# A change to a kernel

A Trainium2 kernel in raw Bass for eight cores. Each change is traced through the code before it is run; then its result is given, and at the end why.

## The inputs

From the reference program:

~~~python
kernel_name = 'mk_prb_d1_jaxref_1024_9348d3'
~~~

The reference program's inputs, by name, type and shape, before any split over the cores:

~~~text
L0_attn_h_t: float32 [8, 2048, 1024]
L0_attn_W_DQ: float32 [1024, 32]
L0_attn_b_DQ: float32 [32]
L0_attn_W_UQ: float32 [32, 1024]
L0_attn_b_UQ: float32 [1024]
L0_attn_W_DKV: float32 [1024, 32]
L0_attn_b_DKV: float32 [32]
L0_attn_W_UK: float32 [32, 1024]
L0_attn_b_UK: float32 [1024]
L0_attn_W_UV: float32 [32, 1024]
L0_attn_b_UV: float32 [1024]
L0_attn_W_QR: float32 [32, 256]
L0_attn_b_QR: float32 [256]
L0_attn_W_KR: float32 [1024, 32]
L0_attn_b_KR: float32 [32]
L0_attn_W_O: float32 [1024, 1024]
L0_attn_b_O: float32 [1024]
L0_ffn_router_w: float32 [8, 1024]
L0_ffn_router_b: float32 [8]
L0_ffn_temperature: float32 [1]
L0_ffn_wg: float32 [8, 1024, 2048]
L0_ffn_wp: float32 [8, 1024, 2048]
L0_ffn_wo: float32 [8, 2048, 1024]
~~~

## The kernel

This version passes the check below. Parts that the changes do not touch are left out, as marked.

~~~python
import math
import contextlib
import numpy as np
import ml_dtypes
import concourse.bass as bass
import concourse.mybir as mybir
F32 = mybir.dt.float32
BF16 = mybir.dt.bfloat16
F16 = mybir.dt.float16
I32 = mybir.dt.int32
AF = mybir.ActivationFunctionType
ALU = mybir.AluOpType
AX = mybir.AxisListType
D = 1024
# ... lines 15 to 22 left out
CAP = 544
# ... lines 24 to 32 left out
SEM_NAMES = (["qc", "qk", "qwo", "qc2", "xw", "xs", "yi", "wt", "wl", "sc", "as"]
             + ["x%d" % i for i in range(XSLOTS)]
             + ["al%d" % i for i in range(4)] + ["yg%d" % i for i in range(5)]
             + ["w%d" % i for i in range(NW)]
             + ["t_pre", "t_tr", "t_pj", "t_tm", "t_q", "t_s", "t_pv", "t_uz", "t_gt", "t_wp",
# ... lines 38 to 44 stand in the diff
GPOS = {"A1": 0, "A2": 1, "P1": 2, "P2": 3, "A3": 4, "P3": 5, "A4": 6}
# ... lines 46 to 52 stand in the diff
        for nm, o in GPOS.items():
            if n % GLEN == o:
                out.append((nm, n // GLEN))
    if n == A5POS:
        out.append(("A5", 0))
    if n == RKPOS:
        out.append(("RK", 0))
    if n == LSPOS:
        out.append(("LS", 0))
    return out
V_TILES = [0, 2, 4, 6, 8, 10, 12, 13, 14, 15]
def copied(i):
# ... lines 65 to 71 stand in the diff
    if e % 2 == 0 or ft not in YFT:
        return []
    i = 4 * (e // 2) + 2 * YFT.index(ft)
    return [i, i + 1]
def plan():
    where, before, last, order = {}, {}, {}, [0, 1, 2, 3]
    def use(u, allowed):
        k = [x for x in order if x in allowed][0]
        order.remove(k)
# ... lines 81 to 118 stand in the diff
    if k == "Q":
        return "v_q", i + 1
# ... lines 121 to 127 stand in the diff
        return "v_g", 10 * i + 8
    if k == "P3":
        return "s_g", 4 * i + 4
    if k == "RK":
        return "v_t", 27
    if k == "LS":
        return "v_ls", 3
    if k == "W":
# ... lines 136 to 138 left out
    if k == "X":
        return "v_x", 5 * i + use[2] + 1
    if k == "G":
        return "s_relu", 16 * i + use[2] + 1
    if k == "P":
        return "v_h", 16 * i + use[2] + 1
    return "v_ea", 5 * i + use[2] + 1
def build_nc(T):
    NT = T // 128
    NB = T // 512
    WHERE, BEFORE = plan()
# ... lines 150 to 152 left out
    dw = {}
    for nm, shp in [("wo_attn", [H * DK, D]), ("wg", [E, D, FF]), ("wp", [E, D, FF]), ("wexp", [E, FF, D]),
                    ("pw", [33, 4 * D]), ("pq", [33, H * DHR]), ("bo", [D]), ("pk", [128, KF])]:
        dw[nm] = nc.dram_tensor(nm, shp, F32, kind="ExternalInput").ap()
    dw["pb"] = nc.dram_tensor("pb", [128, 512], BF16, kind="ExternalInput").ap()
# ... lines 158 to 161 left out
    with contextlib.ExitStack() as stack:
        en = stack.enter_context
        S = {}
# ... lines 165 to 181 left out
        ]:
            S[nm] = en(nc.sbuf_tensor("s_" + nm, shp, dt)).ap()
        pb = en(nc.psum_tensor("psum8", [128, 4096], F32)).ap()
# ... lines 185 to 187 left out
        ring = S["ring"]
# ... lines 189 to 197 left out
        hT = S["moe"][:, 0:16 * CAP].rearrange("p (f t) -> p f t", f=16)
        xsb = S["moe"][:, 16 * CAP:16 * CAP + 5 * D].rearrange("p (j d) -> p j d", j=5)
        yg = [S["yg"][:, j, :] for j in range(4)]
        yg.append(S["moe"][:, 16 * CAP + 5 * D:16 * CAP + 7 * D].bitcast(F32))
        WO = ring[:, 8:10, :].rearrange("p a (c d) -> p (a c) d", d=D)
# ... lines 203 to 237 left out
        def bank(b, w=512):
            return pb[:, b * 512: b * 512 + w]
        def bankb(b, w=1024):
            return pbf[:, b * 1024: b * 1024 + w]
        def slot(k):
            return pb[:, k * 1024:(k + 1) * 1024]
        @block.sync
        def _(q):
# ... lines 246 to 249 left out
            q.dma_start(out=S["cb"], in_=dw["pb"]).then_inc(m["qc"], 16)
            q.dma_start(out=S["cf"], in_=dw["pk"][:, 0:KW]).then_inc(m["qc2"], 16)
            q.dma_start(out=wst, in_=dw["pk"][:, KW:KF].rearrange("p (k w) -> p k w", k=3)).then_inc(m["qc2"], 16)
            for i in range(2, XSLOTS):
                load_x(i)
            for i in range(NT):
                q.wait_ge(m["p_r"], i + 1)
                q.dma_start(out=dy[i * 128:(i + 1) * 128, :], in_=xin[:, i % XSLOTS, :]).then_inc(m["yi"], 16)
                q.dma_start(out=dxn[i * 128:(i + 1) * 128, :], in_=xn[:, i, :]).then_inc(m["xw"], 16)
                if i + XSLOTS < NT:
                    q.wait_ge(m["yi"], 16 * (i + 1))
                    load_x(i + XSLOTS)
            q.wait_ge(m["v_wt"], 3)
            q.dma_start(out=dwt.rearrange("(i p) e -> p i e", p=128), in_=gexv).then_inc(m["wt"], 16)
            for b in range(NB):
                q.wait_ge(m["sc"], 80 * (2 * b + 1))
                for k in range(4):
                    i = 4 * b + k
                    q.dma_start(out=yg[k], in_=dy[i * 128:(i + 1) * 128, :]).then_inc(m["al%d" % k], 16)
                for k in range(4):
                    i = 4 * b + k
                    q.wait_ge(m["v_y"], i + 1)
                    q.dma_start(out=dy[i * 128:(i + 1) * 128, :], in_=yg[k]).then_inc(m["as"], 16)
            q.wait_ge(m["yi"], 16 * NT)
# ... lines 274 to 277 left out
            with q.If(bad > 0):
# ... lines 279 to 286 left out
                for b in range(E * 4):
# ... lines 288 to 291 left out
                    for j in range(4):
                        n = 4 * b + j
                        q.wait_ge(m["r_so"], n + 1)
                        q.dma_start(out=dor2[n * 128:(n + 1) * 128, :], in_=S["yg"][:, 0, :]).then_inc(m["r_st"], 16)
# ... lines 296 to 303 left out
        def _(g):
            g.memset(warm, 0.0).then_inc(m["p_wm"], 1)
            g.dma_start(out=pre[0:33, 0:4096], in_=dw["pw"]).then_inc(m["qk"], 16)
            g.dma_start(out=S["c0"], in_=dw["bo"].rearrange("(o d) -> o d", o=1)).then_inc(m["qk"], 16)
            g.dma_start(out=S["Gt"][64:97, :, 32:64], in_=dw["pq"].rearrange("p (h c) -> p h c", h=8)).then_inc(m["qk"], 16)
            def load_w(e, i):
                w = NW * e + i
                dst = ring[:, w % NW, :]
                if i < 8:
                    hf, gp, ch = i // 4, (i % 4) // 2, i % 2
                    if e >= 1:
                        g.wait_ge(m["t_p" if gp else "t_g"], 16 * (e - 1) + 8 * hf + 8)
                    src = dw["wp" if gp else "wg"][e, :, hf * 1024:(hf + 1) * 1024]
                    g.dma_start(out=dst.rearrange("p (c f) -> p c f", c=4),
                                in_=src.rearrange("(p c) f -> p c f", c=8)[:, 4 * ch:4 * ch + 4, :]).then_inc(m["w%d" % i], 16)
                else:
                    k = i - 8
                    if e >= 1:
                        if k < 3:
                            g.wait_ge(m["t_wf"], 3 * (e - 1) + k + 1)
                        else:
                            g.wait_ge(m["t_o"], 5 * e)
                    src = dw["wexp"][e, k * 512:(k + 1) * 512, :]
                    g.dma_start(out=dst.rearrange("p (f d) -> p f d", f=4),
                                in_=src.rearrange("(f p) d -> p f d", p=128)).then_inc(m["w%d" % i], 16)
# ... lines 329 to 335 left out
                                         ).then_inc(m["xs"], 16)
            def gather_y(e):
                if e >= 1:
# ... lines 339 to 359 stand in the diff
                                     bounds_check=T - 1, oob_is_err=False).then_inc(m["sc"], 16)
            for i in range(NT):
                g.wait_ge(m["s_xn"], i + 1)
                g.tensor_scalar(xin[:, i % XSLOTS, :], xin[:, i % XSLOTS, :], S["rsd"][:, i, 1:2], S["nmr"][:, i:i + 1],
                                ALU.mult, ALU.add).then_inc(m["p_r"], 1)
# ... lines 365 to 367 left out
                if i == 12:
                    g.wait_ge(m["x3"], 32)
                    load_w(0, 0)
                    load_w(0, 1)
            g.wait_ge(m["w0"], 16)
# ... lines 373 to 382 stand in the diff
            g.tensor_tensor(oev.rearrange("p (k i) e -> p k i e", k=2),
                            S["oh"].rearrange("p k (i e) -> p k i e", e=8),
                            S["tok"].unsqueeze(1).broadcast_to([128, 2, NT, 8]), ALU.mult).then_inc(m["p_mv"], 1)
            g.wait_ge(m["p_mv"], 2)
            g.wait_ge(m["v_g"], 40)
            g.tensor_tensor(obv[:, 0:NT, :].rearrange("p j (e a) -> p j e a", a=5),
                            oev[:, 0:NT, :].unsqueeze(3).broadcast_to([128, NT, 8, 5]),
                            oa[:, 0:NT, :].unsqueeze(2).broadcast_to([128, NT, 8, 5]), ALU.mult).then_inc(m["p_mv"], 1)
# ... lines 391 to 406 stand in the diff
                if e >= 1:
                    gather_y(e)
# ... lines 409 to 416 stand in the diff
            g.wait_ge(m["v_fl"], 1)
            bad = g.value_load(S["fl"][0:1, 1:2])
            with g.If(bad > 0):
# ... lines 420 to 425 left out
                for b in range(E * 4):
                    e = b // 4
                    for k in range(4):
                        if b >= 1 or k >= 1:
                            g.wait_ge(m["r_vh"], 16 * b + 4 * k)
                        for i, nm in ((0, "wg"), (1, "wp")):
                            g.dma_start(out=rwc[:, i, :].rearrange("p (c f) -> p c f", c=8),
                                        in_=dw[nm][e, :, k * 512:(k + 1) * 512].rearrange("(p c) f -> p c f", c=8)
# ... lines 434 to 436 left out
                    for k in range(4):
                        g.dma_start(out=rwc[:, 2 + k, :].rearrange("p (f d) -> p f d", f=4),
                                    in_=dw["wexp"][e, k * 512:(k + 1) * 512, :].rearrange("(f p) d -> p f d", p=128)
                                    ).then_inc(m["r_wo"], 16)
                g.wait_ge(m["r_st"], 16 * E * 16)
                for i in range(NT):
# ... lines 443 to 449 left out
                    g.tensor_scalar(rgx[:, 0, :], rgx[:, 0, :], S["rsd"][:, i, 1:2], S["nmr"][:, i:i + 1],
                                    ALU.mult, ALU.add).then_inc(m["r_pr"], 1)
        @block.tensor
        def _(t):
# ... lines 454 to 477 left out
            def project(B):
# ... lines 479 to 485 left out
                else:
                    t.wait_ge(m["s_pj"], 2 * B)
# ... lines 488 to 492 left out
            def token_major(B):
                t.wait_ge(m["v_rt"], B + 1)
                t.wait_ge(m["s_pj"], 2 * B + 1)
# ... lines 496 to 508 left out
            for i in range(NT):
                t.wait_ge(m["s_xn"], i + 1)
# ... lines 511 to 536 left out
            def take(use):
                b = BEFORE[use]
                if b is not None:
                    sem, n = freed(b)
                    t.wait_ge(m[sem], n)
                elif WHERE[use] == 0:
                    t.wait_ge(m["v_tr"], copied(NT - 1)[0])
                    t.wait_ge(m["s_tr"], copied(NT - 1)[1])
                elif WHERE[use] == 1:
                    t.wait_ge(m["v_tm"], 2 * NB)
                elif WHERE[use] == 2:
                    t.wait_ge(m["v_pre"], 6)
                return WHERE[use]
            def q_proj(u):
                k = take(("Q", u))
                qb, gg = u // 2, u % 2
                if u == 0:
                    t.wait_ge(m["s_pj"], 2 * NB)
                for p in range(2):
                    h = 4 * gg + 2 * p
                    mm = t.matmul(pb[:, k * 1024 + p * 512:k * 1024 + (p + 1) * 512],
                                  S["Gt"][64:97, h:h + 2, :].rearrange("p h c -> p (h c)"),
                                  S["P96"][64:97, qb * 512:(qb + 1) * 512], start=True, stop=True)
                mm.then_inc(m["t_q"], 1)
            def scores(u, kt, p):
                n2 = 2 * (16 * u + kt) + p
                k = take(("S", n2))
                if kt == 0 and p == 0:
                    t.wait_ge(m["v_q"], u + 1)
                t.matmul(bank(2 * k), S["P96"][0:64, kt * 128:(kt + 1) * 128], S["qt"][0:64, u % 2, p, :],
                         start=True, stop=True)
                t.matmul(bank(2 * k + 1), S["kk2"][64:128, kt * 128:(kt + 1) * 128], S["qt"][64:128, u % 2, p, :],
                         start=True, stop=True).then_inc(m["t_s"], 1)
            def values(u, kt):
                n = 16 * u + kt
                t.wait_ge(m["s_ex"], 2 * n + 2)
                if kt == 0:
                    take(("U", u))
                    if u == 0:
                        t.wait_ge(m["v_tm"], 2 * NB)
                for b, w in ((6, S["ckt"][:, kt, :]), (7, S["onesb"][:, 0:32])):
                    for j in range(4):
                        mm = t.matmul(pb[32 * j:32 * j + 32, b * 512:(b + 1) * 512], w,
                                      S["Eb"][:, (2 * n + j // 2) % 4, (j % 2) * 512:(j % 2 + 1) * 512],
                                      start=(kt == 0), stop=(kt == 15))
                mm.then_inc(m["t_pv"], 1)
            def out_proj(i):
                k = take(("Y", i))
                t.wait_ge(m["v_un"], 2 * (i // 4) + 2)
# ... lines 586 to 592 left out
            def out_weights(i):
                k = take(("W", i))
                t.wait_ge(m["qwo"], 16)
                for dh in range(2):
                    if i < 2:
                        for h4 in range(4):
                            h = 4 * i + h4
                            mm = t.matmul(pb[32 * h4:32 * h4 + 32, (2 * k + dh) * 512:(2 * k + dh + 1) * 512],
                                          wuvT[:, h, 0:32], WO[:, h, dh * 512:(dh + 1) * 512], start=True, stop=True)
                    else:
                        for h in range(H):
                            mm = t.matmul(pb[0:1, (2 * k + dh) * 512:(2 * k + dh + 1) * 512], wuvT[:, h, 32:33],
                                          WO[:, h, dh * 512:(dh + 1) * 512], start=(h == 0), stop=(h == H - 1))
                mm.then_inc(m["t_wp"], 1)
            def gating(n2):
                for nm, it in gate_steps(n2):
# ... lines 609 to 613 left out
                    if nm == "P2":
                        k = take((nm, it))
# ... lines 616 to 619 left out
                    if nm == "P3":
                        k = take((nm, it))
# ... lines 622 to 625 left out
                    if nm == "RK":
                        k = take((nm, it))
# ... lines 628 to 635 left out
                    if nm == "LS":
                        k = take((nm, it))
# ... lines 638 to 642 left out
                                t.wait_ge(m["v_ob"], 2)
                            mm = t.matmul(pb[:, k * 1024:k * 1024 + 40], obh[:, :, j], obv[:, j, :],
                                          start=(j == 0), stop=(j == 2 * NT - 1))
# ... lines 646 to 662 stand in the diff
                    t.wait_ge(m["xs"], 5 * 16 * (e + 1))
                r = 128 if j < 4 else 32
                for c in range(8):
                    mm = t.transpose(bankb(2 * k)[:, c * 128:c * 128 + r], xsb[0:r, j, c:D:8], S["eyeb"][0:r, 0:r])
                mm.then_inc(m["t_x"], 1)
            def up(e, ft, i, nm, sem):
                k = take((nm, e, ft))
                for c in range(8):
                    wi = 4 * (ft // 8) + 2 * i + c // 4
                    if ft % 8 == 0 and c % 4 == 0:
                        t.wait_ge(m["w%d" % wi], 16 * (e + 1))
                    wt = ring[:, wi, :].rearrange("p (c f) -> p c f", c=4)
                    for th in range(2):
# ... lines 676 to 728 stand in the diff
            with t.If(bad > 0):
                for b in range(E * 4):
# ... lines 731 to 738 left out
                    for ft in range(16):
# ... lines 740 to 744 left out
                        for i, sem in ((0, "r_tg"), (1, "r_tp")):
                            wt = rwc[:, i, :].rearrange("p (c f) -> p c f", c=8)
                            for c in range(8):
                                mm = t.matmul(bank(i), wt[:, c, (ft % 4) * 128:(ft % 4 + 1) * 128], S["xT"][:, c, 0:512],
# ... lines 749 to 752 left out
                    for j in range(4):
# ... lines 754 to 756 left out
                        for f in range(16):
                            wt = rwc[:, 2 + f // 4, :].rearrange("p (f d) -> p f d", f=4)
                            for dh in range(2):
                                mm = t.matmul(bank(2 + dh), hT[:, f, j * 128:(j + 1) * 128],
                                              wt[:, f % 4, dh * 512:(dh + 1) * 512], start=(f == 0), stop=(f == 15))
# ... lines 762 to 801 left out
        def _(v):
# ... lines 803 to 825 left out
            def temperature():
# ... lines 827 to 830 left out
                v.tensor_scalar(S["rbB"], S["cf"][:, KR:KR + 8], tp[:, 2:3], None, ALU.mult).then_inc(m["v_t"], 1)
# ... lines 832 to 841 left out
            def norm(i):
                v.wait_ge(m["s_sd"], i + 1)
# ... lines 844 to 846 left out
                v.scalar_tensor_tensor(S["nmr"][:, i:i + 1], S["mv"][:, i, 0:1], -1.0, S["rsd"][:, i, 0:1],
                                       ALU.mult, ALU.mult).then_inc(m["v_nm"], 1)
# ... lines 849 to 889 left out
            def d1(it):
                v.wait_ge(m["v_g"], 10 * it)
                v.reduce_max(gs[:, :, 0:1], lav, axis=AX.X).then_inc(m["v_g"], 1)
                v.wait_ge(m["v_g"], 10 * it + 1)
                v.tensor_tensor(lav, lav, gs[:, :, 0:1].broadcast_to([128, NT, 8]), ALU.subtract).then_inc(m["v_g"], 1)
            def top2():
                n = [3]
                def after(k=None):
                    v.wait_ge(m["v_t"], n[0] if k is None else k)
# ... lines 899 to 904 left out
                v.wait_ge(m["s_g"], 13)
# ... lines 906 to 942 left out
            def ranks_of(k):
# ... lines 944 to 946 left out
                v.tensor_tensor(gexv, oh1, rk, ALU.mult).then_inc(m["v_g"], 1)
                v.tensor_tensor(lav, oh2, rk, ALU.mult).then_inc(m["v_g"], 1)
                v.tensor_copy(S["rk"], pb[:, o:o + 128]).then_inc(m["v_t"], 1)
                v.reduce_max(gs[0:1, 0, 7:8], pb[0:1, o + 512:o + 520], axis=AX.X).then_inc(m["v_t"], 1)
                r, a = S["rab"][:, 0], S["rab"][:, 1]
                v.wait_ge(m["v_g"], 32)
                v.reduce_sum(r[:, 0, :].unsqueeze(2), gexv, axis=AX.X).then_inc(m["v_g"], 1)
                v.reduce_sum(r[:, 1, :].unsqueeze(2), lav, axis=AX.X).then_inc(m["v_g"], 1)
# ... lines 955 to 958 left out
                for q in range(3):
                    v.wait_ge(m["v_g"], 35 + q)
                    v.scalar_tensor_tensor(a, r, 128.0 * (q + 2), a, ALU.is_ge, ALU.add).then_inc(m["v_g"], 1)
                v.wait_ge(m["v_g"], 38)
                rb = S["rb16"]
                v.scalar_tensor_tensor(rb.rearrange("p (k i) -> p k i", k=2), a, -128.0, r, ALU.mult, ALU.add
# ... lines 965 to 974 left out
                v.tensor_tensor(obv[:, NT:2 * NT, :].rearrange("p j (e a) -> p j e a", a=5),
                                oev[:, NT:2 * NT, :].unsqueeze(3).broadcast_to([128, NT, 8, 5]),
                                oa[:, NT:2 * NT, :].unsqueeze(2).broadcast_to([128, NT, 8, 5]), ALU.mult
                                ).then_inc(m["v_ob"], 1)
            def lists_of(k):
                o = k * 1024
                v.wait_ge(m["t_gt"], 11)
                v.tensor_scalar(S["lst"], pb[:, o:o + 40], -1.0, 0.0, ALU.add, ALU.max).then_inc(m["v_ls"], 1)
            def scatter_lists(k):
                o = k * 1024
                v.tensor_scalar(S["lz"], pb[:, o:o + 40], 0.0, float(2 * T), ALU.is_equal, ALU.mult).then_inc(m["v_ls"], 1)
                v.wait_ge(m["v_ls"], 2)
                v.scalar_tensor_tensor(S["lsts"], pb[:, o:o + 40], -1.0, S["lz"], ALU.add, ALU.add).then_inc(m["v_ls"], 1)
            def weight_rows():
                for k, (oh, dst) in enumerate(((oh1, gexv), (oh2, lav))):
                    v.tensor_tensor(dst, oh, S["w12"][:, k, :].unsqueeze(2).broadcast_to([128, NT, 8]), ALU.mult
                                    ).then_inc(m["v_wt"], 1)
                v.wait_ge(m["v_wt"], 2)
                v.tensor_tensor(gexv, gexv, lav, ALU.add).then_inc(m["v_wt"], 1)
# ... lines 994 to 1021 stand in the diff
                v.tensor_tensor(yg[i % 4], yg[i % 4], slot(WHERE[("Y", i)]), ALU.add).then_inc(m["v_y"], 1)
            def gating(n2):
                for nm, it in gate_steps(n2):
                    if nm == "A1":
                        v.wait_ge(m["s_g"], 4 * it + 1)
                        v.reduce_sum(gs[:, :, 1:2], gexv, axis=AX.X).then_inc(m["v_g"], 1)
                    if nm == "A2":
                        v.wait_ge(m["s_g"], 4 * it + 2)
# ... lines 1030 to 1032 left out
                        v.reduce_max(cs[:, 0, :], laT, axis=AX.X).then_inc(m["v_g"], 1)
                    if nm == "P1":
                        o = WHERE[(nm, it)] * 1024
                        v.wait_ge(m["t_gt"], 3 * it + 1)
                        v.reduce_max(gs[0:8, 0, 3:4], pb[0:8, o:o + 128], axis=AX.X).then_inc(m["v_g"], 1)
                        v.wait_ge(m["v_g"], 10 * it + 6)
                        v.tensor_scalar(cs[0:8, 1, :], S["eyef"][0:8, 0:8], gs[0:8, 0, 3:4], None, ALU.mult
                                        ).then_inc(m["v_g"], 1)
                    if nm == "P2":
                        o = WHERE[(nm, it)] * 1024
# ... lines 1043 to 1045 left out
                    if nm == "A3":
                        v.wait_ge(m["s_g"], 4 * it + 3)
                        v.reduce_sum(cs[:, 2, :], gexT, axis=AX.X).then_inc(m["v_g"], 1)
                    if nm == "A4":
                        v.wait_ge(m["s_g"], 4 * it + 4)
# ... lines 1051 to 1056 left out
                    if nm == "RK":
                        ranks_of(WHERE[(nm, it)])
                    if nm == "LS":
                        lists_of(WHERE[(nm, it)])
            def weights(i):
                k = WHERE[("W", i)]
                v.wait_ge(m["t_wp"], i + 1)
                if i < 2:
                    v.tensor_copy(S["wpr"][:, i, :], slot(k)).then_inc(m["v_pre"], 1)
                else:
                    v.wait_ge(m["qk"], 3 * 16)
                    for dh in range(2):
                        v.tensor_tensor(S["c0"][:, dh * 512:(dh + 1) * 512], bank(2 * k + dh)[0:1, :],
                                        S["c0"][:, dh * 512:(dh + 1) * 512], ALU.add).then_inc(m["v_pre"], 1)
# ... lines 1071 to 1082 stand in the diff
                v.wait_ge(m["t_x"], 5 * e + j + 1)
                v.tensor_copy(S["xT"][:, :, j * 128:j * 128 + r], bankb(2 * k).rearrange("p (c t) -> p c t", c=8)[:, :, 0:r]
                              ).then_inc(m["v_x"], 1)
            def range_sums():
                v.reduce_max(cs[:, 0, 0:1], S["zst"][:, 0:8], axis=AX.X).then_inc(m["v_zf"], 1)
                v.tensor_reduce(cs[:, 0, 1:2], S["zst"][:, 8:16], axis=AX.X, op=ALU.min).then_inc(m["v_zf"], 1)
# ... lines 1089 to 1092 left out
                v.tensor_tensor(cs[:, 0, 3:4], cs[:, 0, 0:1], cs[:, 0, 2:3], ALU.add).then_inc(m["v_zf"], 1)
            def set_flag():
# ... lines 1095 to 1097 left out
                v.tensor_tensor(gs[0:1, 0, 5:6], gs[0:1, 0, 6:7], bank(6)[0:1, 0:1], ALU.add).then_inc(m["v_fl2"], 1)
                v.wait_ge(m["v_fl2"], 3)
                v.tensor_scalar(S["fl"][0:1, 1:2], gs[0:1, 0, 5:6], 1.0, None, ALU.min).then_inc(m["v_fl"], 1)
            for j in range(5):
                evac_rows(0, j)
            weight_rows()
            for e in range(E):
                for ft in range(16):
                    k = WHERE[("P", e, ft)]
                    n = 16 * e + ft
                    v.wait_ge(m["s_relu"], n + 1)
                    v.wait_ge(m["t_p"], n + 1)
                    v.tensor_tensor(hT[:, ft, :].rearrange("p (a b) -> p a b", a=2),
# ... lines 1111 to 1131 stand in the diff
            with v.If(bad > 0):
                v.wait_ge(m["sc"], 80 * E)
                v.memset(rzr, 0.0).then_inc(m["r_sl"], 1)
                v.memset(rrl, 1.0).then_inc(m["r_sl"], 1)
                v.tensor_tensor(gk, S["rk"].rearrange("p (i e) -> p i e", e=8),
                                S["ec"][:, 2:3, :].broadcast_to([128, NT, 8]), ALU.add).then_inc(m["r_sl"], 1)
                v.wait_ge(m["r_sl"], 3)
                v.tensor_tensor(gexv, oh1, gk, ALU.mult).then_inc(m["r_sl"], 1)
                v.tensor_tensor(lav, oh2, gk, ALU.mult).then_inc(m["r_sl"], 1)
                v.wait_ge(m["r_sl"], 5)
                v.reduce_sum(gs[:, :, 0:1], gexv, axis=AX.X).then_inc(m["r_sl"], 1)
                v.reduce_sum(gs[:, :, 1:2], lav, axis=AX.X).then_inc(m["r_sl"], 1)
                v.wait_ge(m["r_sl"], 7)
                v.tensor_copy(rsl.rearrange("p k i -> p i k"), gs[:, :, 0:2]).then_inc(m["r_sl"], 1)
                for b in range(E * 4):
# ... lines 1147 to 1150 left out
                    for ft in range(16):
# ... lines 1152 to 1154 left out
                        v.tensor_tensor(hT[:, ft, 0:512], S["rl"][:, 0, 0:512], bank(1), ALU.mult).then_inc(m["r_vh"], 1)
                for i in range(NT):
                    for h in range(H):
# ... lines 1158 to 1162 left out
                        v.reduce_max(rst[:, 0:1], pb[:, 0:T], axis=AX.X).then_inc(m["r_vz"], 1)
                        v.wait_ge(m["r_vz"], 2 * n + 1)
                        v.tensor_scalar(rst[:, 1:2], rst[:, 0:1], -SC, None, ALU.mult).then_inc(m["r_vm"], 1)
# ... lines 1166 to 1187 left out
                    v.tensor_tensor(xt, xt, pb[:, 4 * 512:6 * 512], ALU.add).then_inc(m["r_vy"], 1)
        @block.scalar
        def _(s):
            def sqrt(i):
# ... lines 1192 to 1194 left out
                s.activation(out=S["rsd"][:, i, 1:2], in_=S["mv"][:, i, 1:2], func=AF.Sqrt, bias=S["epsc"]
                             ).then_inc(m["s_sd"], 1)
            def evac_pj(B):
# ... lines 1198 to 1200 left out
                s.activation(out=S["P96"][0:96, B * 512:(B + 1) * 512], in_=pb[0:96, 2 * 512:3 * 512],
                             func=AF.Identity, bias=S["bcat"]).then_inc(m["s_pj"], 1)
                s.activation(out=S["kk2"][64:128, B * 512:(B + 1) * 512], in_=pb[0:64, 2 * 512:3 * 512],
                             func=AF.Identity, bias=S["bcat"][0:64, :]).then_inc(m["s_pj"], 1)
            def evac_x(i):
# ... lines 1206 to 1210 left out
                s.activation(out=xbk[B % 2][:, :, j * 128:(j + 1) * 128],
                             in_=bankb(o).rearrange("p (c t) -> p c t", c=8), func=AF.Copy).then_inc(m["s_tr"], 1)
            sqrt(0)
            for i in range(NT + 4):
                if i + 1 < NT:
                    sqrt(i + 1)
                if i < NT:
                    s.wait_ge(m["v_nm"], 2 * i + 2)
                    s.activation(out=xn[:, i, :], in_=xin[:, i % XSLOTS, :], func=AF.Identity, bias=S["nmr"][:, i:i + 1],
                                 scale=S["rsd"][:, i, 0:1]).then_inc(m["s_xn"], 1)
# ... lines 1221 to 1226 left out
            def exp(n2):
                s.wait_ge(m["t_s"], n2 + 1)
                if n2 == 0:
                    s.wait_ge(m["t_tm"], NB)
                s.activation(out=S["Eb"][:, n2 % 4, :], in_=slot(WHERE[("S", n2)]), func=AF.Exp, scale=SC
                             ).then_inc(m["s_ex"], 1)
            def gating(n2):
                for nm, it in gate_steps(n2):
                    if nm == "A1":
                        s.wait_ge(m["v_g"], 10 * it + 2)
                        s.activation(out=S["gex"], in_=S["la"], func=AF.Exp).then_inc(m["s_g"], 1)
                    if nm == "A2":
                        s.wait_ge(m["v_g"], 10 * it + 3)
                        s.activation(out=gs[:, :, 2:3].squeeze(2), in_=gs[:, :, 1:2].squeeze(2), func=AF.Ln
                                     ).then_inc(m["s_g"], 1)
                    if nm == "A3":
                        s.wait_ge(m["v_g"], 10 * it + 8)
                        s.activation(out=S["gex"], in_=S["la"], func=AF.Exp).then_inc(m["s_g"], 1)
                    if nm == "A4":
                        o = WHERE[("P3", it)] * 1024
                        s.wait_ge(m["t_gt"], 3 * it + 3)
                        s.activation(out=cs[:, 3, :], in_=pb[:, o:o + 8], func=AF.Ln).then_inc(m["s_g"], 1)
# ... lines 1249 to 1259 stand in the diff
                    s.wait_ge(m["t_g"], n + 1)
                    if n >= 2:
                        s.wait_ge(m["v_h"], n - 1)
# ... lines 1263 to 1271 stand in the diff
                s.wait_ge(m["r_sl"], 8)
                for i in range(NT):
                    s.wait_ge(m["r_x"], 16 * (i + 1))
# ... lines 1275 to 1278 left out
                for b in range(E * 4):
                    for ft in range(16):
# ... lines 1281 to 1284 left out
                        s.activation(out=S["rl"][:, 0, 0:512], in_=bank(0), func=AF.Relu).then_inc(m["r_sr"], 1)
                    for j in range(4):
# ... lines 1287 to 1290 left out
                        s.activation(out=S["yg"][:, 0, :], in_=pb[:, 2 * 512:4 * 512], func=AF.Copy).then_inc(m["r_so"], 1)
# ... lines 1292 to 1296 left out
def make_in_map(x_core, inputs):
    f32 = np.float32
    mm = {"x": np.ascontiguousarray(np.asarray(x_core, f32))}
    key = {
        "wo_attn": "L0_attn_W_O", "bo": "L0_attn_b_O",
# ... lines 1302 to 1304 left out
        mm[k] = np.ascontiguousarray(np.asarray(inputs[src], f32))
# ... lines 1306 to 1338 left out
~~~

## The check

Each version is built for the chip and then run in the instruction-level simulator with its race detector on. The run must end, and the outputs must be finite and agree with the reference within bounds. A version can fail by a data race, a semaphore race, a deadlock, NaN or inf, wrong values, a read of memory that it has not written, or a refusal by the build. The simulator fills memory that was never written with NaN and refuses most reads of bytes that still belong to an earlier tile.

## Change 1, to the kernel above

~~~diff
--- before.py
+++ after.py
@@ -38,7 +38,7 @@
                 "t_x", "t_g", "t_p", "t_o", "t_wf", "t_y",
                 "v_pre", "v_st", "v_nm", "v_tr", "v_tm", "v_q", "v_uz", "v_rz", "v_un", "v_g", "v_t",
                 "v_h", "v_x", "v_ea", "v_y", "v_wt",  "v_zf", "v_wc", "v_rt", "v_ob", "v_ls", "p_mv", "p_wm", "v_tk", "s_tr", "v_fl", "v_fl2", "t_zf",
-                "s_sd", "s_xn", "s_pj", "s_ex", "s_g", "s_relu", "p_r"]
+                "s_sd", "s_xn", "s_pj", "s_ex", "s_g", "s_relu", "s_uz", "v_e4", "p_r"]
              + ["r_z", "r_x", "r_xn", "r_sc", "r_sl", "r_xs", "r_w", "r_wo", "r_tx", "r_vx", "r_tg", "r_tp", "r_sr", "r_vh",
                 "r_to", "r_so", "r_st", "r_tq", "r_vq", "r_ts", "r_vm", "r_se", "r_te", "r_ve", "r_tu", "r_vz",
                 "r_vu", "r_tn", "r_vn", "r_ty", "r_g", "r_pr", "r_vc", "r_vy", "r_y"])
@@ -46,7 +46,7 @@
 GLEN = 7
 A5POS = 3 * GLEN
 RKPOS = A5POS + 10
-LSPOS = RKPOS + 1
+LSPOS = RKPOS + 9
 def gate_steps(n):
     out = []
     if n < 3 * GLEN:
@@ -65,7 +65,15 @@
     nv = len([x for x in V_TILES if x <= i])
     return nv, i + 1 - nv
 UNIT_OF = {_e: _e + 1 for _e in range(7)}
+K1 = 10
+JORD = (0, 4, 1, 2, 3)
+XAT = ((0,), (1, 2), (3,), (4,), ())
+WFT = (7, 8, 9)
 YFT = (5, 6)
+def key_tiles(e):
+    if e not in UNIT_OF:
+        return []
+    return list(range(K1 if e == 0 else 0, 16))
 def next_unit(e):
     return UNIT_OF.get(e + 1)
 def projected(e, ft):
@@ -81,38 +89,41 @@
         order.append(k)
         where[u], before[u], last[k] = k, last.get(k), u
     use(("Q", 0), (0, 1, 2))
-    use(("U", 0), (3,))
-    for kt in range(16):
-        for n2 in (2 * kt, 2 * kt + 1):
+    for n in range(16 + K1):
+        if n % 16 == 0:
+            use(("U", n // 16), (3,))
+        for n2 in (2 * n, 2 * n + 1):
             use(("S", n2), (0, 1, 2))
             for nm, it in gate_steps(n2):
                 if nm[0] == "P" or nm in ("RK", "LS"):
                     use((nm, it), (0, 1, 2))
-    for x in (("LS", 0), ("Q", 1)):
-        use(x, (0, 1, 2))
+        if n == 8:
+            use(("Q", 1), (0, 1, 2))
     for j in range(5):
         use(("X", 0, j), (0, 1, 2))
     for e in range(E):
         u = UNIT_OF.get(e)
-        if u is not None:
+        kts = key_tiles(e)
+        if u is not None and e >= 1:
             use(("U", u), (3,))
         for ft in range(16):
             use(("G", e, ft), (0, 1) if u is not None else (0, 1, 2))
-            if u is not None:
-                use(("S", 32 * u + 2 * ft), (2,))
+            if ft < len(kts):
+                use(("S", 32 * u + 2 * kts[ft]), (2,))
             use(("P", e, ft), (0, 1) if u is not None else (0, 1, 2))
-            if u is not None:
-                use(("S", 32 * u + 2 * ft + 1), (2,))
-            if e == 0 and ft in (1, 2, 3):
-                use(("W", ft - 1), (0, 1))
+            if ft < len(kts):
+                use(("S", 32 * u + 2 * kts[ft] + 1), (2,))
+            if e == 0 and ft in WFT:
+                use(("W", WFT.index(ft)), (0, 1))
             for i in projected(e, ft):
                 use(("Y", i), (0, 1))
-        for j in range(5):
-            use(("O", e, j), (0, 1, 2))
-            if j == 1 and next_unit(e) is not None:
+        for q in range(5):
+            use(("O", e, q), (0, 1, 2))
+            if q == 1 and next_unit(e) is not None:
                 use(("Q", next_unit(e)), (0, 1, 2))
             if e + 1 < E:
-                use(("X", e + 1, j), (0, 1, 2))
+                for j in XAT[q]:
+                    use(("X", e + 1, j), (0, 1, 2, 3) if q >= 1 else (0, 1, 2))
     return where, before
 def freed(use):
     k, i = use[0], use[1]
@@ -121,7 +132,7 @@
     if k == "S":
         return "s_ex", i + 1
     if k == "U":
-        return "v_uz", 2 * i + 2
+        return ("v_uz", 2 * i) if i >= 1 else ("s_uz", 2)
     if k == "P1":
         return "v_g", 10 * i + 6
     if k == "P2":
@@ -339,21 +350,22 @@
                     g.wait_ge(m["sc"], 80 * e)
                 if e % 2 == 1:
                     g.wait_ge(m["as"], 64 * (e // 2 + 1))
-                for j in range(5):
+                for j in JORD:
                     r = 128 if j < 4 else 32
                     off = bass.IndirectOffsetOnAxis(ap=S["lst"][0:r, 5 * e + j:5 * e + j + 1], axis=0)
                     g.indirect_dma_start(out=S["wl"][0:r, e % 2, j, :], out_offset=None, in_=dwt, in_offset=off
                                          ).then_inc(m["wl"], 16)
-                for j in range(5):
+                for j in JORD:
                     r = 128 if j < 4 else 32
                     off = bass.IndirectOffsetOnAxis(ap=S["lst"][0:r, 5 * e + j:5 * e + j + 1], axis=0)
                     g.indirect_dma_start(out=yg[j][0:r, :], out_offset=None, in_=dy, in_offset=off
                                          ).then_inc(m["yg%d" % j], 16)
-            def scatter_y(e, j):
-                if j == 0:
-                    for q in range(5):
-                        g.wait_ge(m["yg%d" % q], 16 * (e + 1))
-                g.wait_ge(m["v_ea"], 5 * e + j + 1)
+            def scatter_y(e, q):
+                if q == 0:
+                    for j in range(5):
+                        g.wait_ge(m["yg%d" % j], 16 * (e + 1))
+                g.wait_ge(m["v_ea"], 5 * e + q + 1)
+                j = JORD[q]
                 r = 128 if j < 4 else 32
                 off = bass.IndirectOffsetOnAxis(ap=S["lsts"][0:r, 5 * e + j:5 * e + j + 1], axis=0)
                 g.indirect_dma_start(out=dy, out_offset=off, in_=yg[j][0:r, :], in_offset=None,
@@ -373,10 +385,6 @@
             load_w(0, 2)
             g.wait_ge(m["w1"], 16)
             load_w(0, 3)
-            g.wait_ge(m["yi"], 16 * NT)
-            g.dma_start(out=WO, in_=dw["wo_attn"].rearrange("(c p) d -> p c d", p=128)).then_inc(m["qwo"], 16)
-            load_w(0, 4)
-            load_w(0, 5)
             g.wait_ge(m["t_pj"], NB)
             g.wait_ge(m["v_tk"], 1)
             g.wait_ge(m["v_t"], 18)
@@ -391,16 +399,20 @@
             g.wait_ge(m["xw"], NT * 16)
             g.wait_ge(m["v_ls"], 1)
             gather_x(0)
+            g.wait_ge(m["yi"], 16 * NT)
+            load_w(0, 4)
+            load_w(0, 5)
+            g.dma_start(out=WO, in_=dw["wo_attn"].rearrange("(c p) d -> p c d", p=128)).then_inc(m["qwo"], 16)
             load_w(0, 6)
             load_w(0, 7)
             load_w(0, 10)
             load_w(0, 11)
+            g.wait_ge(m["t_wp"], 3)
+            load_w(0, 8)
+            load_w(0, 9)
             g.wait_ge(m["wt"], 16)
             g.wait_ge(m["v_ls"], 3)
-            g.wait_ge(m["t_wp"], 3)
             gather_y(0)
-            load_w(0, 8)
-            load_w(0, 9)
             for e in range(E):
                 if e + 1 < E:
                     gather_x(e + 1)
@@ -409,8 +421,8 @@
                 if e + 1 < E:
                     for i in range(8):
                         load_w(e + 1, i)
-                for j in range(5):
-                    scatter_y(e, j)
+                for q in range(5):
+                    scatter_y(e, q)
                 if e + 1 < E:
                     for i in range(8, NW):
                         load_w(e + 1, i)
@@ -646,17 +658,17 @@
                         mm.then_inc(m["t_gt"], 1)
             q_proj(0)
             keep_busy(5, 7)
-            for kt in range(16):
+            for n in range(16 + K1):
                 for p in range(2):
-                    scores(0, kt, p)
-                    if kt == 0:
+                    scores(n // 16, n % 16, p)
+                    if n == 0:
                         keep_busy(3, 7)
-                    gating(2 * kt + p)
-                if kt > 0:
-                    values(0, kt - 1)
-            values(0, 15)
-            gating(LSPOS)
-            q_proj(1)
+                    gating(2 * n + p)
+                if n == 8:
+                    q_proj(1)
+                if n > 0:
+                    values((n - 1) // 16, (n - 1) % 16)
+            values(1, K1 - 1)
             def x_tile(e, j):
                 k = take(("X", e, j))
                 if j == 0:
@@ -676,53 +688,68 @@
                         mm = t.matmul(bank(2 * k + th, HC), wt[:, c % 4, (ft % 8) * 128:(ft % 8 + 1) * 128],
                                       S["xT"][:, c, th * HC:(th + 1) * HC], start=(c == 0), stop=(c == 7))
                 mm.then_inc(m[sem], 1)
-            def down(e, j):
-                k = take(("O", e, j))
-                r = 128 if j < 4 else 32
+            def down(e, q):
+                k = take(("O", e, q))
+                j = JORD[q]
                 for f in range(16):
-                    if j == 0:
+                    if q == 0:
                         if f % 4 == 0:
                             t.wait_ge(m["w%d" % (8 + f // 4)], 16 * (e + 1))
                         t.wait_ge(m["v_h"], 16 * e + f + 1)
                     wt = ring[:, 8 + f // 4, :].rearrange("p (f d) -> p f d", f=4)
                     for dh in range(2):
-                        mm = t.matmul(pb[0:r, (2 * k + dh) * 512:(2 * k + dh + 1) * 512],
-                                      hT[:, f, j * 128:j * 128 + r], wt[:, f % 4, dh * 512:(dh + 1) * 512],
+                        mm = t.matmul(pb[:, (2 * k + dh) * 512:(2 * k + dh + 1) * 512],
+                                      hT[:, f, j * 128:(j + 1) * 128], wt[:, f % 4, dh * 512:(dh + 1) * 512],
                                       start=(f == 0), stop=(f == 15))
-                    if j == 4 and f % 4 == 3 and f < 15:
+                    if q == 4 and f % 4 == 3 and f < 15:
                         mm.then_inc(m["t_wf"], 1)
+                mm.then_inc(m["t_o"], 1)
+            def down_rest(e, q):
+                k = take(("O", e, q))
+                for f4 in range(4):
+                    wt = ring[:, 8 + f4, :].rearrange("p (f d) -> p f d", f=4)
+                    for dh in range(2):
+                        for g4 in range(4):
+                            mm = t.matmul(pb[32 * g4:32 * g4 + 32, (2 * k + dh) * 512:(2 * k + dh + 1) * 512],
+                                          hT[:, 4 * f4 + g4, 512:544], wt[:, g4, dh * 512:(dh + 1) * 512],
+                                          start=(f4 == 0), stop=(f4 == 3))
                 mm.then_inc(m["t_o"], 1)
             def range_flag():
                 t.wait_ge(m["v_zf"], 3)
-                t.wait_ge(m["v_uz"], 16)
+                t.wait_ge(m["v_uz"], 14)
                 t.matmul(bank(6)[0:1, 0:1], cs[:, 0, 3:4], S["onesf"][:, 0:1], start=True, stop=True).then_inc(m["t_zf"], 1)
             for j in range(5):
                 x_tile(0, j)
             for e in range(E):
                 u = UNIT_OF.get(e)
+                kts = key_tiles(e)
                 t.wait_ge(m["v_x"], 5 * (e + 1))
                 for ft in range(16):
                     up(e, ft, 0, "G", "t_g")
-                    if u is not None:
-                        scores(u, ft, 0)
+                    if ft < len(kts):
+                        scores(u, kts[ft], 0)
                     up(e, ft, 1, "P", "t_p")
-                    if u is not None:
-                        scores(u, ft, 1)
-                        if ft > 0:
-                            values(u, ft - 1)
-                    if e == 0 and ft in (1, 2, 3):
-                        out_weights(ft - 1)
+                    if ft < len(kts):
+                        scores(u, kts[ft], 1)
+                    if 0 < ft <= len(kts):
+                        values(u, kts[ft - 1])
+                    if e == 0 and ft in WFT:
+                        out_weights(WFT.index(ft))
                     for i in projected(e, ft):
                         out_proj(i)
-                for j in range(5):
-                    down(e, j)
-                    if j == 0 and u is not None:
+                for q in range(5):
+                    if JORD[q] == 4:
+                        down_rest(e, q)
+                    else:
+                        down(e, q)
+                    if q == 0 and len(kts) == 16:
                         values(u, 15)
-                    if j == 1 and next_unit(e) is not None:
+                    if q == 1 and next_unit(e) is not None:
                         q_proj(next_unit(e))
                     if e + 1 < E:
-                        x_tile(e + 1, j)
-                    elif j == 0:
+                        for j in XAT[q]:
+                            x_tile(e + 1, j)
+                    elif q == 0:
                         range_flag()
             t.wait_ge(m["v_fl"], 1)
             bad = t.value_load(S["fl"][0:1, 1:2])
@@ -994,28 +1021,42 @@
             def evac_q(u, k):
                 v.wait_ge(m["t_q"], u + 1)
                 v.tensor_copy(S["qt"][:, u % 2, :, :].rearrange("p a b -> p (a b)"), slot(k)).then_inc(m["v_q"], 1)
+            def copy_unit(u):
+                v.wait_ge(m["t_pv"], 16 * (u + 1))
+                v.wait_ge(m["v_un"], u)
+                v.wait_ge(m["v_rz"], 2 * u)
+                v.tensor_copy(S["ucp"], bank(6)).then_inc(m["v_uz"], 1)
+                v.tensor_copy(S["zcp"], bank(7)).then_inc(m["v_uz"], 1)
             def finish_unit(u):
                 qb, gg = u // 2, u % 2
-                v.wait_ge(m["t_pv"], 16 * (u + 1))
                 if u >= 1:
-                    v.wait_ge(m["v_un"], u)
-                    v.wait_ge(m["v_rz"], 2 * u)
-                v.tensor_copy(S["ucp"], bank(6)).then_inc(m["v_uz"], 1)
-                v.tensor_copy(S["zcp"], bank(7)).then_inc(m["v_uz"], 1)
-                v.wait_ge(m["v_uz"], 2 * u + 2)
+                    v.wait_ge(m["v_uz"], 2 * u)
+                else:
+                    v.wait_ge(m["s_uz"], 2)
                 v.reciprocal(S["rz"], S["zcp"]).then_inc(m["v_rz"], 1)
                 v.wait_ge(m["v_rz"], 2 * u + 1)
                 v.tensor_tensor(S["un"][:, gg, qb * 512:(qb + 1) * 512], S["ucp"], S["rz"], ALU.mult
                                 ).then_inc(m["v_un"], 1)
                 v.reduce_max(S["zst"][:, u:u + 1], S["zcp"], axis=AX.X)
                 v.tensor_reduce(S["zst"][:, 8 + u:9 + u], S["zcp"], axis=AX.X, op=ALU.min).then_inc(m["v_rz"], 1)
-            def add_expert(e, j):
-                r = 128 if j < 4 else 32
-                v.wait_ge(m["t_o"], 5 * e + j + 1)
+            def add_expert(e, q):
+                j = JORD[q]
+                ps = slot(WHERE[("O", e, q)])
+                v.wait_ge(m["t_o"], 5 * e + q + 1)
                 v.wait_ge(m["wl"], 80 * (e + 1))
                 v.wait_ge(m["yg%d" % j], 16 * (e + 1))
-                v.scalar_tensor_tensor(yg[j][0:r, :], slot(WHERE[("O", e, j)])[0:r, :], S["wl"][0:r, e % 2, j, e:e + 1],
-                                       yg[j][0:r, :], ALU.mult, ALU.add).then_inc(m["v_ea"], 1)
+                if j < 4:
+                    v.scalar_tensor_tensor(yg[j], ps, S["wl"][:, e % 2, j, e:e + 1], yg[j], ALU.mult, ALU.add
+                                           ).then_inc(m["v_ea"], 1)
+                else:
+                    w, yt = S["wl"][0:32, e % 2, j, e:e + 1], yg[j][0:32, :]
+                    for g4 in range(3):
+                        if g4 >= 1:
+                            v.wait_ge(m["v_e4"], 3 * e + g4)
+                        v.scalar_tensor_tensor(yt, ps[32 * g4:32 * g4 + 32, :], w, yt, ALU.mult, ALU.add
+                                               ).then_inc(m["v_e4"], 1)
+                    v.wait_ge(m["v_e4"], 3 * e + 3)
+                    v.scalar_tensor_tensor(yt, ps[96:128, :], w, yt, ALU.mult, ALU.add).then_inc(m["v_ea"], 1)
             def add_projection(i):
                 v.wait_ge(m["al%d" % (i % 4)], 16 * (i // 4 + 1))
                 v.wait_ge(m["t_y"], i + 1)
@@ -1071,12 +1112,13 @@
             evac_q(0, WHERE[("Q", 0)])
             v.wait_ge(m["v_tm"], 2 * NB)
             d1(0)
-            for n2 in range(32):
+            for n2 in range(32 + 2 * K1):
+                if n2 == 17:
+                    evac_q(1, WHERE[("Q", 1)])
                 gating(n2)
-            gating(LSPOS)
-            finish_unit(0)
-            evac_q(1, WHERE[("Q", 1)])
-            scatter_lists(WHERE[("LS", 0)])
+                if n2 == LSPOS:
+                    scatter_lists(WHERE[("LS", 0)])
+                    finish_unit(0)
             def evac_rows(e, j):
                 k = WHERE[("X", e, j)]
                 r = 128 if j < 4 else 32
@@ -1111,21 +1153,24 @@
                                     S["rl"][:, n % 2, :].rearrange("p (a b) -> p a b", a=2),
                                     slot(k).rearrange("p (a b) -> p a b", a=2)[:, :, 0:HC], ALU.mult
                                     ).then_inc(m["v_h"], 1)
-                    if e == 0 and ft in (1, 2, 3):
-                        weights(ft - 1)
+                    if e == 0 and ft in WFT:
+                        weights(WFT.index(ft))
                     for i in projected(e, ft):
                         add_projection(i)
                     if e + 1 == E and ft == 10:
                         range_sums()
-                for j in range(5):
-                    if j == 1 and next_unit(e) is not None:
+                for q in range(5):
+                    add_expert(e, q)
+                    if q == 1 and next_unit(e) is not None:
                         evac_q(next_unit(e), WHERE[("Q", next_unit(e))])
-                    add_expert(e, j)
                     if e + 1 < E:
-                        evac_rows(e + 1, j)
-                    elif j == 0:
+                        for j in XAT[q]:
+                            evac_rows(e + 1, j)
+                    elif q == 0:
                         set_flag()
-                    if j == 1 and e in UNIT_OF:
+                    if q == 0 and e in UNIT_OF:
+                        copy_unit(UNIT_OF[e])
+                    if q == 1 and e in UNIT_OF:
                         finish_unit(UNIT_OF[e])
             v.wait_ge(m["v_fl"], 1)
             bad = v.value_load(S["fl"][0:1, 1:2])
@@ -1249,11 +1294,16 @@
                     if nm == "A5":
                         s.wait_ge(m["v_g"], 30)
                         s.activation(out=S["gex"], in_=S["la"], func=AF.Exp).then_inc(m["s_g"], 1)
-            for n2 in range(32):
+            for n2 in range(32 + 2 * K1):
                 exp(n2)
                 gating(n2)
+                if n2 == 33:
+                    s.wait_ge(m["t_pv"], 16)
+                    s.activation(out=S["ucp"], in_=bank(6), func=AF.Copy).then_inc(m["s_uz"], 1)
+                    s.activation(out=S["zcp"], in_=bank(7), func=AF.Copy).then_inc(m["s_uz"], 1)
             for e in range(E):
                 u = UNIT_OF.get(e)
+                kts = key_tiles(e)
                 for ft in range(16):
                     k = WHERE[("G", e, ft)]
                     n = 16 * e + ft
@@ -1263,9 +1313,9 @@
                     s.activation(out=S["rl"][:, n % 2, :].rearrange("p (a b) -> p a b", a=2),
                                  in_=slot(k).rearrange("p (a b) -> p a b", a=2)[:, :, 0:HC], func=AF.Relu
                                  ).then_inc(m["s_relu"], 1)
-                    if u is not None:
-                        exp(32 * u + 2 * ft)
-                        exp(32 * u + 2 * ft + 1)
+                    if ft < len(kts):
+                        exp(32 * u + 2 * kts[ft])
+                        exp(32 * u + 2 * kts[ft] + 1)
             s.wait_ge(m["v_fl"], 1)
             bad = s.value_load(S["fl"][0:1, 1:2])
             with s.If(bad > 0):
~~~

### Trace

1. Hunks in order.
- Semaphores `s_uz` and `v_e4` added. `LSPOS` goes from 32 to 40.
- `K1`, `JORD`, `XAT`, `WFT`, `key_tiles` added.
- `plan()`: 26 key tiles up front (unit 0 and ten of unit 1), `Q 1` at n=8, `W` at ft 7..9, `X` spread by `XAT` with slot 3 (banks 6, 7) allowed.
- `freed("U")`: `s_uz` 2 or `v_uz` 2i.
- Pool: gathers and scatters in `JORD` order. The `yi` wait, `WO` and w4, w5 go after `gather_x(0)`; w8, w9 go before `gather_y(0)`.
- PE: new loops, `down_rest` in four column tiles, `range_flag` waits `v_uz` 14.
- Vector: `copy_unit` split off, `add_expert` adds four quadrants, evacuations moved.
- Scalar: 52 exps, then copies of banks 6 and 7 at n2=33.

2. Score and value counts. The first loop runs n=0..25, giving `S` 0..51 and values 0..24, then `values(1, 9)` gives `t_pv` 26. At e=0, `kts` is 10..15: ft 0..5 issue scores 52..63, and `0 < ft <= len(kts)` issues values for tiles 10..15 at ft 1..6. `t_pv` reaches 32, which `copy_unit(1)` waits for. For e=1..6, `kts` has 16 tiles, ft 1..15 issue values 0..14, and q=0 issues `values(u, 15)`. Scalar runs `range(52)` and then `32*u + 2*kts[ft]`, starting at 52. The three agree.

3. Does an exp overwrite an `Eb` slot that values still reads? `exp(n2)` reuses slot n2-4, read by values n-2. It waits `t_s` n2+1, and scores n is issued after values n-2. Matmuls complete in program order (the Trainium skill's TensorE page). At the seam, scores(1,10) follows `values(1, 9)`. Closed.

4. Unit 0's banks. PE at n=17 runs `values(1, 0)`, whose `take(("U", 1))` waits `s_uz` 2. Scalar, after exp 33, waits `t_pv` 16, which `values(0, 15)` at n=16 supplies and which needs only `s_ex` 32. The two copies then increment `s_uz` to 2. No cycle, and `start` at kt=0 cannot reach banks 6 and 7 during the copy. `finish_unit(0)` waits `s_uz` 2 on Vector before reading `ucp` and `zcp`.

5. Later units. `copy_unit(1)` waits `v_un` 1 and `v_rz` 2, both from `finish_unit(0)` at n2=40, so the old `ucp` and `zcp` are consumed. It brings `v_uz` to 2, matching `freed` for U1 and the wait `2 * u`. Unit 7 ends at e=6 with `v_uz` 14, which is the `range_flag` wait. `v_rz` still gains two per unit.

6. Query 1. PE issues `q_proj(1)` after `gating(17)`; Vector waits for it before its own `gating(17)`. Could this deadlock? The plan near n=8 is S16, P1, S17, P2, Q1 over three slots, so Q1 follows P1, freed by `v_g` 26 in Vector's `gating(16)`. PE's P2 needs P1's result, also before the evacuation. S18 takes S17's slot, and S19 takes P2's, freed after Vector passes. No cycle. `qt[:, 1]` has no earlier user, and `evac_q(2)` overwrites `qt[:, 0]` only after `t_q` 3, behind unit 0's scores on PE.

7. Lists. RK is at 31 and LS at 40, both below 52. Vector's `lists_of` gives `v_ls` 1, then `scatter_lists` gives 2 and 3 in the same trip, before `finish_unit(0)`. The slot's next use waits for 3. Pool's operand work needs `v_g` 40 from `ranks_of` at 31, reached before PE's LS. No circular wait among the printed lines.

8. Slots at the end of an expert: O0, X0, O1, Q, X1, X2, O2, X3, O3, X4, O4. With slot 3 oldest, X1 takes slot 3 after U and waits `v_uz` 2u. Vector's q=0 order is `add_expert`, `evac_rows(.,0)`, `copy_unit`, and PE has already issued `values(u, 15)`. Q follows O0; X2 follows X0; O2 follows O1; X3 follows Q; O3 follows X2; X4 follows X1; O4 follows O2. Vector frees each before the point where it must wait for the successor: q=1 runs `add_expert`, `evac_q`, rows 1 and 2. The next U waits for an X in slot 3, already covered by `v_x`. At e=7, `range_flag` touches bank 6 after `v_x` 40 and `v_uz` 14. Closed.

9. `down_rest`. For g4 the operand is `hT[:, 4*f4+g4, 512:544]` with `wt[:, g4]`, so f covers 0..15 once over the four quadrants. Each output of 32 partitions starts at 0, 32, 64 or 96. `start` at f4=0 occurs once per quadrant and bank. The Trainium skill's PSUM page says the clear covers only the quadrants written, so the four groups do not disturb one another. One `t_o` per call. Inputs are ready: q=0 waited for w8..w11 and every `v_h`.

10. `add_expert` for j=4. Inputs are one PSUM block plus `w` and `yt`, both SBUF at partition 0. Is the quadrant mix legal? The Vector page's refusal compares SBUF inputs only, and they agree; only one tensor input is PSUM. `v_e4` runs 3e+1, 3e+2, 3e+3 with waits for each, so every read of `yt` follows the preceding write. The fourth operation increments `v_ea`, keeping 5 per expert. `scatter_y(e, q)` maps q to the same `JORD[q]`.

11. Weight recycling. `t_wf` increments at q=4, where j=3 uses `down`, three per expert, after `down_rest` has read all chunks. `load_w` at k=3 waits `t_o` 5e. Both hold.

12. Pool order at e=0. Loads 6 and 7 precede the wait `t_wp` 3. PE reaches `out_weights(2)` at ft=9, needing w4..w7, `qwo` and `v_x`, all issued earlier. `WO` lies in ring 8, 9 and is overwritten only after `t_wp` 3. `gather_y(0)` then needs `wt`, from `weight_rows`, which Vector ran before the expert loop. W slots are freed by Vector's `weights` after the same ft's product. `wpr` is first needed at e=1, ft=5. `out_proj` then needs `v_un` 2, set at e=0, q=1.

13. The moved `yi` wait. It formerly preceded Pool's `oev` work, `gather_x(0)`, and so the `xT` and early `hT` writes. It now precedes only w4 onward, `WO` and `gather_y(0)`. Would any earlier write hit `xin` while a store reads it? The allocation of `xin`, `oev`, `moe` and `xT` is in omitted lines. Every ring load that followed the old wait still follows it, and `dy` is first gathered after it. No printed line shows a conflict; likewise nothing shows `ucp` sharing bytes with live gating scratch at n2=33.

14. Weighing: no printed count, slot or order fails. The riskiest new accesses are the second use of banks 6, 7 by unit 1, closed by `("s_uz", 2)`, and X tiles there, closed by `v_uz` 2u. What remains is possible aliasing behind the moved `yi` wait, which would be a race. The forecast is that the version passes.

Verdict before the run: it passes the check (chance of passing: 79 in 100).

### Result

The version passed the check. It also gave the right result on a Trainium2 chip.

## Why change 1 passed

A near version deadlocked:

~~~text
DeadlockException: Deadlock detected!
simulate(): machine quiescent with 5 timeline(s) still parked — deadlock:
  Core 0: PE waits for DVE, DVE waits for PE.
  The program has branches, so an instruction said to be still to come may never run.
  Core 0: PE is stuck at I-3750 (EventSemaphore, just before kernel.py:678): sem_v_uz (Sem166) is 0 and must be >= 2. DVE I-31707 (TensorCopy, kernel.py:1031) would add 1, but comes 7 instructions after I-31700, where DVE is stuck; 13 more instructions would add to it.
[cut]
~~~

From that version to this one:

~~~diff
--- before.py
+++ after.py
@@ -1022,13 +1022,13 @@
                 v.wait_ge(m["t_q"], u + 1)
                 v.tensor_copy(S["qt"][:, u % 2, :, :].rearrange("p a b -> p (a b)"), slot(k)).then_inc(m["v_q"], 1)
+            def copy_unit(u):
+                v.wait_ge(m["t_pv"], 16 * (u + 1))
+                v.wait_ge(m["v_un"], u)
+                v.wait_ge(m["v_rz"], 2 * u)
+                v.tensor_copy(S["ucp"], bank(6)).then_inc(m["v_uz"], 1)
+                v.tensor_copy(S["zcp"], bank(7)).then_inc(m["v_uz"], 1)
             def finish_unit(u):
                 qb, gg = u // 2, u % 2
-                v.wait_ge(m["t_pv"], 16 * (u + 1))
                 if u >= 1:
-                    v.wait_ge(m["v_un"], u)
-                    v.wait_ge(m["v_rz"], 2 * u)
-                if u >= 1:
-                    v.tensor_copy(S["ucp"], bank(6)).then_inc(m["v_uz"], 1)
-                    v.tensor_copy(S["zcp"], bank(7)).then_inc(m["v_uz"], 1)
                     v.wait_ge(m["v_uz"], 2 * u)
                 else:
@@ -1169,4 +1169,6 @@
                     elif q == 0:
                         set_flag()
+                    if q == 0 and e in UNIT_OF:
+                        copy_unit(UNIT_OF[e])
                     if q == 1 and e in UNIT_OF:
                         finish_unit(UNIT_OF[e])
~~~

The easiest place to break is the reuse of banks 6 and 7. Slot 3 belongs to `("U", 1)`. At the end of expert 0 the order is O0, X0, O1, Q, X1, and `("X", 1, 1)` gets slot 3 as the oldest of four. Its `take` therefore waits for `freed(("U", 1))`, which is `v_uz` 2.

Vector is in order and must supply those two increments before it blocks on X1. The line that does so is `copy_unit(UNIT_OF[e])` under `if q == 0 and e in UNIT_OF`. It runs before the q=1 trip, where `XAT[1]` is `(1, 2)` and `evac_rows` waits for `t_x`. The copy's own needs (`t_pv` 32, `v_un` 1, `v_rz` 2) come from work ahead of X1.

In the near version the copies sat inside `finish_unit`, called at q=1 after those `evac_rows`. PE waited for the copy before transposing X1, and Vector waited for PE before copying. The message shows this: `sem_v_uz` "is 0 and must be >= 2", with the TensorCopy "7 instructions after" where DVE is stuck. The printed part does not name DVE's wait; it is likely the `t_x` wait in `evac_rows(1, 1)`. The rule comes from the code, `plan()` with `freed`, and the message confirms it.

The trace in hindsight. The forecast was right. Step 8 decided it: it put X1 in slot 3 behind `v_uz` 2u and set out Vector's q=0 order with `copy_unit`. Step 14 credits only the wait, while the place of the copy is what keeps it satisfiable.

Step 8 is false for e=6: "Q follows O0; X2 follows X0; O2 follows O1; X3 follows Q". There `next_unit(6)` is None, so no Q is placed; X2 follows O0, O2 follows X0 and X3 follows O1. Vector still frees each in time.

Step 13 left the aliasing behind the moved `yi` wait open on omitted allocations. The race detector found none in the simulator, and the chip run gave the right result. Step 12's W release rested partly on omitted lines.

To carry over. When a slot plan lets a new tile take banks whose release is a copy on an in-order engine, check that this engine issues the copy before it waits for that new tile, also for experts where one of the planned uses is absent.
